# A change to a kernel

A Trainium2 kernel in Tile. Each change is traced through the code before it is run; then its result is given, and at the end why.

## The inputs

The reference program's inputs, by name, type and shape:

~~~text
x: float32 [32, 64, 256]
cond_1024: float32 [32, 256]
L0_cond_W_q: float32 [256, 256]
L0_cond_b_q: float32 [256]
L0_cond_W_kv: float32 [256, 512]
L0_cond_b_kv: float32 [512]
L0_cond_no_op_k: float32 [1, 16, 1, 16]
L0_cond_no_op_v: float32 [1, 16, 1, 16]
L0_cond_W_proj: float32 [256, 256]
L0_cond_b_proj: float32 [256]
L0_ffn_router_w: float32 [256, 8]
L0_ffn_router_b: float32 [8]
L0_ffn_w1: float32 [8, 256, 1024]
L0_ffn_b1: float32 [8, 1024]
L0_ffn_w2: float32 [8, 1024, 256]
L0_ffn_b2: float32 [8, 256]
L1_cond_gate_w: float32 [768, 4]
L1_cond_gate_b: float32 [4]
L1_cond_time_w: float32 [256, 8]
L1_cond_time_b: float32 [8]
L1_cond_ew1: float32 [4, 256, 1024]
L1_cond_eb1: float32 [4, 1024]
L1_cond_ew2: float32 [4, 1024, 256]
L1_cond_eb2: float32 [4, 256]
L1_cond_sw1: float32 [256, 1024]
L1_cond_sb1: float32 [1024]
L1_cond_sw2: float32 [1024, 256]
L1_cond_sb2: float32 [256]
L1_ffn_Wr: float32 [256, 8]
L1_ffn_br: float32 [8]
L1_ffn_W1: float32 [8, 256, 1024]
L1_ffn_b1: float32 [8, 1024]
L1_ffn_W2: float32 [8, 1024, 256]
L1_ffn_b2: float32 [8, 256]
L2_cond_Wx: float32 [256, 256]
L2_cond_Wh: float32 [256, 256]
L2_cond_b: float32 [256]
L2_ffn_Wr: float32 [256, 8]
L2_ffn_W1: float32 [8, 256, 1024]
L2_ffn_b1: float32 [8, 1024]
L2_ffn_W2: float32 [8, 1024, 256]
L2_ffn_b2: float32 [8, 256]
L3_cond_w_q: float32 [256, 256]
L3_cond_b_q: float32 [256]
L3_cond_w_k: float32 [256, 256]
L3_cond_b_k: float32 [256]
L3_cond_w_v: float32 [256, 256]
L3_cond_b_v: float32 [256]
L3_cond_w_o: float32 [256, 256]
L3_cond_b_o: float32 [256]
L3_cond_w_f1: float32 [256, 1024]
L3_cond_b_f1: float32 [1024]
L3_cond_w_f2: float32 [1024, 256]
L3_cond_b_f2: float32 [256]
L3_cond_w_ada: float32 [256, 1536]
L3_cond_b_ada: float32 [1536]
L3_ffn_w_gate: float32 [704, 256]
L3_ffn_w_up: float32 [704, 256]
L3_ffn_w_down: float32 [256, 704]
~~~

## The kernel

This version passes the check below. Parts that the changes do not touch are left out, as marked.

~~~python
import math
from contextlib import ExitStack
import concourse.bass as bass
import concourse.tile as tile
from concourse import mybir
from concourse.masks import make_identity
from concourse._compat import with_exitstack
F32 = mybir.dt.float32
BF16 = mybir.dt.bfloat16
I32 = mybir.dt.int32
U32 = mybir.dt.uint32
AF = mybir.ActivationFunctionType
# ... lines 13 to 16 left out
P = 128
NB = 32
NS = 64
N = NB * NS
NT = N // P
D = 256
DC = D // P
FF = 1024
FC = FF // P
NE = 8
NH = 16
HD = 16
GT = 4
NG = NT // GT
DX = D + NE
GR = 256
# ... lines 33 to 39 left out
class Kernel:
    def __init__(self, ctx, tc, I, out):
        self.ctx, self.tc, self.nc, self.I, self.out = ctx, tc, tc.nc, I, out
# ... lines 43 to 47 left out
        self.dp = pool("tables", 1, space=DRAM)
        self.psa = pool("psum_a", 4, space=PSUM)
        self.psw = pool("psum_w", 2, space=PSUM)
    def bank(self):
        return self.psa.tile([P, 512], F32, name="bank", tag="bank")
# ... lines 53 to 60 left out
    def row_broadcast(self, pool, name, row, width, parts=P, tag=None, engine=None):
        t = pool.tile([parts, width], F32, name=name, tag=tag or name)
        (engine or self.nc.sync).dma_start(t, row.partition_broadcast(parts))
        return t
    def transposed(self, out, srcs):
        ps = self.bank()
# ... lines 67 to 84 left out
    def constants(self):
        nc, cp, I = self.nc, self.cp, self.I
        self.ident = cp.tile([P, P], F32, name="ident")
# ... lines 88 to 92 left out
        self.before = cp.tile([P, P], F32, name="before")
        nc.gpsimd.memset(self.before, 1.0)
        nc.gpsimd.affine_select(self.before, self.before, pattern=[[1, P]], compare_op=ALU.is_gt,
                                fill=0.0, base=0, channel_multiplier=-1)
# ... lines 97 to 110 left out
        iota = cp.tile([P, P], I32, name="iota_i")
        nc.gpsimd.iota(iota, pattern=[[1, P]], base=0, channel_multiplier=0)
        self.iota = cp.tile([P, P], F32, name="iota")
        nc.vector.tensor_copy(self.iota, iota)
        part = cp.tile([P, 1], I32, name="part_i")
        nc.gpsimd.iota(part, pattern=[[0, 1]], base=0, channel_multiplier=1)
        self.part = cp.tile([P, 1], F32, name="part")
# ... lines 118 to 120 left out
        self.bias = {}
        rows = {"a": [("L0_ffn_b1", 64), ("L1_ffn_b1", 64)],
                "b": [("L1_cond_eb1", 32), ("L1_cond_sb1", 8), ("L2_ffn_b1", 64), ("L3_cond_b_f1", 8)]}
        for key, parts in rows.items():
            n = sum(k for _, k in parts)
            r = cp.tile([P, P], F32, name=f"bias_rows_{key}")
            cols = cp.tile([P, P], F32, name=f"bias_cols_{key}")
            at = 0
# ... lines 129 to 144 left out
        ps = self.bank()
# ... lines 146 to 150 left out
    def softmax(self, pool, out, logits, shape, scale=None):
# ... lines 152 to 157 left out
        ex = pool.tile([p, n, k], F32, name="sm_exp")
# ... lines 159 to 179 left out
    def count_before(self, pool, flags, ne=NE):
        nc = self.nc
        ps = self.bank()
# ... lines 183 to 194 left out
    def slots(self, pool, sel, capacity, name):
# ... lines 196 to 225 left out
        ps = self.bank()
# ... lines 227 to 240 left out
        read = self.cp.tile([P, NE * nchunk], I32, name=f"{name}_read")
# ... lines 242 to 245 left out
        add = self.cp.tile([P, NE * nchunk], I32, name=f"{name}_add")
        nc.vector.tensor_copy(add, tok)
        return read, add, nchunk
    def gates(self, pool, CT, w, b, name):
        nc = self.nc
        wr = pool.tile([P, DC, NE], F32, name=f"{name}_w")
        nc.sync.dma_start(wr, w.rearrange("(c p) e -> p c e", p=P))
        ps = self.bank()
        for t in range(NT):
            for c in range(DC):
                nc.tensor.matmul(ps[:, t * NE:(t + 1) * NE], CT[:, c, t * P:(t + 1) * P], wr[:, c, :],
                                 start=(c == 0), stop=(c == DC - 1))
        logits = pool.tile([P, NT, NE], F32, name=f"{name}_l")
        src = ps[:, :NT * NE].rearrange("p (t e) -> p t e", e=NE)
        if b is None:
            nc.vector.tensor_copy(logits, src)
        else:
            br = self.row_broadcast(pool, f"{name}_b", b, NE)
            nc.vector.tensor_tensor(logits, src, br.unsqueeze(1).to_broadcast([P, NT, NE]), ALU.add)
        return logits
    def load_w1(self, src, engine=None):
        w = self.wp.tile([P, DC, FF], F32, name="w1", tag="w1")
        (engine or self.nc.sync).dma_start(w, src.rearrange("(c p) f -> p c f", p=P))
        return w
    def load_w2(self, src, engine=None):
        w = self.wp.tile([P, FC, D], F32, name="w2", tag="w2")
        (engine or self.nc.sync).dma_start(w, src.rearrange("(f p) d -> p f d", p=P))
        return w
    def hidden(self, pool, xT, w1, bias, func, cols):
        nc = self.nc
        h = pool.tile([P, FC, cols], F32, name="hidden", tag="hidden")
        for f in range(FC):
            ps = self.bank()
            for c in range(DC):
                nc.tensor.matmul(ps[:, :cols], w1[:, c, f * P:(f + 1) * P], xT[:, c, :],
                                 start=(c == 0), stop=(c == DC - 1))
            nc.scalar.activation(h[:, f, :cols], ps[:, :cols], func, bias=bias[:, f:f + 1])
        return h
    def project(self, h, w2, at, rows):
        ps = self.bank()
        for f in range(FC):
            self.nc.tensor.matmul(ps[:rows, :D], h[:, f, at:at + rows], w2[:, f, :],
                                  start=(f == 0), stop=(f == FC - 1))
        return ps
    def routed(self, table, acc, read, add, nchunk, capacity, w1s, b1, w2s, b2s, name):
        nc, tc = self.nc, self.tc
        with tc.tile_pool(name=f"{name}_h", bufs=2) as hp, tc.tile_pool(name=f"{name}_g", bufs=2) as gp:
            for e in range(NE):
                w1, w2 = self.load_w1(w1s[e]), self.load_w2(w2s[e])
                b2 = self.row_broadcast(gp, "b2", b2s[e], D)
                xeT = gp.tile([P, DC, nchunk * P], F32, name="xeT")
                chunks = [(c, min(P, capacity - c * P)) for c in range(nchunk)]
                rows_of = []
                for c, rows in chunks:
                    xg = gp.tile([P, DX], F32, name="xg", tag=f"xg{c}")
                    nc.gpsimd.indirect_dma_start(
                        out=xg[:rows], out_offset=None, in_=table,
                        in_offset=bass.IndirectOffsetOnAxis(ap=read[:rows, e * nchunk + c:e * nchunk + c + 1], axis=0),
                        bounds_check=N - 1, oob_is_err=True)
                    rows_of.append(xg)
                    ps = self.bank()
                    for d in range(DC):
                        nc.tensor.transpose(ps[:, d * P:d * P + rows], xg[:rows, d * P:(d + 1) * P],
                                            self.ident[:rows, :rows])
                    self.evacuate(xeT[:, :, c * P:c * P + rows],
                                  ps[:, :D].rearrange("p (d q) -> p d q", q=P)[:, :, :rows])
                h = self.hidden(hp, xeT[:, :, :capacity], w1, b1[:, e * FC:(e + 1) * FC], AF.Gelu, capacity)
                for c, rows in chunks:
                    ps = self.project(h, w2, c * P, rows)
                    y = gp.tile([P, D], F32, name="y", bufs=4)
                    nc.vector.tensor_tensor(y[:rows], ps[:rows, :D], b2[:rows], ALU.add)
                    nc.scalar.activation(y[:rows], y[:rows], AF.Copy, scale=rows_of[c][:rows, D + e:D + e + 1])
                    nc.gpsimd.indirect_dma_start(
                        out=acc,
# ... lines 320 to 326 stand in the diff
        nc.vector.tensor_reduce(cnt, tot, AX.X, ALU.add)
        cnt_i = pool.tile([P, ne], I32, name="cv_cnt_i")
        nc.vector.tensor_scalar(cnt_i, cnt, float(GR - 1), None, ALU.add)
# ... lines 330 to 336 stand in the diff
        base = pool.tile([P, ne], F32, name="cv_base")
        nc.vector.tensor_tensor(base, ends, num, ALU.subtract)
        nc.vector.tensor_scalar(base, base, float(GR), None, ALU.mult)
        slot = pool.tile([P, ne, NT], F32, name="cv_slot")
        nc.vector.tensor_tensor(slot, pos, base.unsqueeze(2).to_broadcast([P, ne, NT]), ALU.add)
        slot_i = pool.tile([P, ne, NT], I32, name="cv_slot_i")
        nc.vector.tensor_copy(slot_i, slot)
# ... lines 344 to 357 stand in the diff
        oh_c = pool.tile(shape, BF16, name="pl_ohc")
        nc.vector.tensor_tensor(oh_c, chunk.unsqueeze(2).to_broadcast(shape),
                                which.unsqueeze(1).to_broadcast(shape), ALU.is_equal)
        give = pool.tile([P, ne, NT, 2, n], BF16, name="pl_give")
        ohv = oh_c.rearrange("p (e t) c -> p e t c", t=NT)
        nc.scalar.mul(give[:, :, :, 1], ohv, self.part)
        for e in range(ne):
            nc.gpsimd.tensor_tensor(
                give[:, e, :, 0], ohv[:, e], self.iota[:, 1:NT + 1].unsqueeze(2).to_broadcast([P, NT, n]), ALU.mult)
        ps = self.bank()
        for e in range(ne):
            oh = pool.tile([P, NT, P], BF16, name="pl_oh", bufs=2)
            nc.vector.tensor_tensor(
                oh, part[:, e, :].unsqueeze(2).to_broadcast([P, NT, P]),
                self.iota.unsqueeze(1).to_broadcast([P, NT, P]), ALU.is_equal)
            for t in range(NT):
                nc.tensor.matmul(ps[:, :2 * n], oh[:, t, :], give[:, e, t].rearrange("p k c -> p (k c)"),
                                 start=(e == 0 and t == 0), stop=(e == ne - 1 and t == NT - 1))
        got = pool.tile([P, 2, n], F32, name="pl_got")
        nc.vector.tensor_copy(got.rearrange("p k c -> p (k c)"), ps[:, :2 * n])
        tok = pool.tile([P, n], F32, name="pl_tok")
        nc.vector.tensor_scalar(tok, got[:, 0], -1.0, float(P), ALU.add, ALU.mult)
        nc.vector.tensor_tensor(tok, tok, got[:, 1], ALU.add)
        add = pool.tile([P, n], F32, name="pl_add")
        nc.vector.tensor_scalar(add, got[:, 0], 0.5, None, ALU.is_lt)
        lift = pool.tile([P, n], F32, name="pl_lift")
        nc.vector.tensor_scalar(lift, self.part.to_broadcast([P, n]), float(N + P), None, ALU.add)
# ... lines 385 to 396 stand in the diff
        nc.vector.tensor_tensor(past, ends.unsqueeze(1).to_broadcast([P, n, ne]),
                                which.unsqueeze(2).to_broadcast([P, n, ne]), ALU.is_le)
# ... lines 399 to 414 stand in the diff
        nc = self.nc
        ev = nc.values_load(expert, engines=[mybir.EngineType.SP], min_val=0, max_val=ne - 1,
                            skip_runtime_bounds_check_because="it is a sum of at most ne - 1 flags, cut at ne - 1")
        w1 = self.load_w1(w1s[bass.ds(ev, 1)].rearrange("e d f -> (e d) f"))
        w2 = self.load_w2(w2s[bass.ds(ev, 1)].rearrange("e f d -> (e f) d"))
        b2 = gp.tile([P, D], F32, name="b2")
        nc.sync.dma_start(b2, b2s[bass.ds(ev, 1)].rearrange("e d -> (e d)").partition_broadcast(P))
# ... lines 422 to 428 stand in the diff
            gate = gp.tile([P, 2, NE], F32, name="gate", tag=f"gate{c}")
            nc.vector.tensor_tensor(gate[:, 0, :ne], xg[:, D:D + ne], one, ALU.mult)
            nc.vector.tensor_reduce(gate[:, 1, 0:1], gate[:, 0, :ne], AX.X, ALU.add)
            rows.append(gate[:, 1, 0:1])
            self.transposed(xeT[:, :, c * P:(c + 1) * P], [xg[:, d * P:(d + 1) * P] for d in range(DC)])
        h = self.hidden(hp, xeT, w1, b1, func, GR)
        for c in range(GR // P):
            ps = self.project(h, w2, c * P, P)
            y = gp.tile([P, D], F32, name="y", bufs=4)
            nc.vector.tensor_tensor(y, ps[:, :D], b2, ALU.add)
            nc.scalar.activation(y, y, AF.Copy, scale=rows[c])
# ... lines 440 to 464 stand in the diff
            most = ne * (N // GR)
            end = nc.values_load(left[0:1, 0:1], min_val=first, max_val=most,
# ... lines 467 to 474 stand in the diff
                    nc.vector.tensor_scalar(at[:, 1:], at[:, 1:], float(half), None, ALU.add)
    def layer0(self):
        nc, tc, I = self.nc, self.tc, self.I
        self.X = self.xp.tile([P, NT, D], F32, name="X", tag="X")
        x_rows = I["x"].rearrange("b s d -> (b s) d").rearrange("(t p) d -> p t d", p=P)
        for g in range(NG):
            nc.sync.dma_start(self.X[:, g * GT:(g + 1) * GT], x_rows[:, g * GT:(g + 1) * GT])
        XT = self.xp.tile([P, DC, N], F32, name="XT", tag="XT")
        self.to_features(XT, self.X)
        C = self.xp.tile([P, NT, DX], F32, name="C", tag="C")
        CT = self.xp.tile([P, DC, N], F32, name="CT", tag="CT")
        table = self.dp.tile([N, DX], F32, name="table0")
        self.acc = acc = self.dp.tile([N + P, D], F32, name="acc")
        self.acc_rows = acc_rows = acc.rearrange("(t p) d -> p t d", p=P)
        nc.scalar.dma_start(acc_rows[:, :NT], self.X)
        nc.scalar.dma_start(acc_rows[:, NT], self.X[:, 0])
        with tc.tile_pool(name="l0c", bufs=1) as kp, tc.tile_pool(name="l0t", bufs=2) as tp:
# ... lines 492 to 497 left out
            bq = self.row_broadcast(kp, "bq", I["L0_cond_b_q"], D)
            bkv = self.row_broadcast(kp, "bkv", I["L0_cond_b_kv"], 2 * D, parts=NB)
            bpr = self.row_broadcast(kp, "bpr", I["L0_cond_b_proj"], D)
            nk = self.row_broadcast(kp, "nk", I["L0_cond_no_op_k"].rearrange("a h b d -> (a h b d)"), D)
            nv = self.row_broadcast(kp, "nv", I["L0_cond_no_op_v"].rearrange("a h b d -> (a h b d)"), D)
            ps = self.bank()
# ... lines 504 to 507 left out
            for g in range(NG):
                kvt = tp.tile([P, GT, 2 * D], F32, name="kvt")
                s = tp.tile([P, GT, 2, NH], F32, name="s")
                for j in range(GT):
                    t = g * GT + j
                    ps = self.wide()
                    for c in range(DC):
                        nc.tensor.matmul(ps[:, :D], XT[:, c, t * P:(t + 1) * P], wq[:, c, :],
# ... lines 516 to 519 left out
                    nc.scalar.copy(kvt[:, j], ps[:, 512:])
# ... lines 521 to 523 left out
                    nc.vector.tensor_reduce(s[:, j].rearrange("p a h -> p (a h)"),
                                            prod.rearrange("p a (h d) -> p (a h) d", d=HD), AX.X, ALU.add)
# ... lines 526 to 533 left out
                at = tp.tile([P, GT, D], F32, name="at", bufs=1)
                at1 = tp.tile([P, GT, D], F32, name="at1", bufs=1)
                shape = [P, GT, NH, HD]
                for j in range(GT):
                    nc.gpsimd.tensor_tensor(
                        at[:, j].rearrange("p (h d) -> p h d", d=HD), nv.rearrange("p (h d) -> p h d", d=HD),
# ... lines 540 to 544 left out
                nc.vector.tensor_tensor(at, at, at1, ALU.add)
                for j in range(GT):
                    t = g * GT + j
                    atT = tp.tile([P, DC, P], F32, name="atT")
                    self.transposed(atT, [at[:, j, c * P:(c + 1) * P] for c in range(DC)])
                    ps = self.bank()
                    for c in range(DC):
                        nc.tensor.matmul(ps[:, :D], atT[:, c, :], wpr[:, c, :], start=(c == 0), stop=(c == DC - 1))
                    nc.vector.tensor_tensor(C[:, t, :D], ps[:, :D], bpr, ALU.add)
        self.to_features(CT, C)
        with tc.tile_pool(name="l0r", bufs=1) as rp:
            gates = self.gates(rp, CT, I["L0_ffn_router_w"], I["L0_ffn_router_b"], "r0")
            dev = self.softmax(rp, C[:, :, D:], gates, [P, NT, NE])
            nc.vector.tensor_scalar(dev, dev, -126.0 * math.log(2.0), None, ALU.max)
            rank = self.ranks(rp, dev, [P, NT, NE])
            nc.scalar.dma_start(table.rearrange("(t p) d -> p t d", p=P), C)
            sel = rp.tile([P, NE, NT], F32, name="sel")
            nc.vector.tensor_scalar(sel, rank.rearrange("p t e -> p e t"), 2.0, None, ALU.is_lt)
            capacity = max(1, math.ceil(N / NE * 1.25))
            read, add, nchunk = self.slots(rp, sel, capacity, "l0")
        self.routed(table, acc, read, add, nchunk, capacity, I["L0_ffn_w1"], self.bias["L0_ffn_b1"],
                    I["L0_ffn_w2"], I["L0_ffn_b2"], "l0f")
        self.X = self.xp.tile([P, NT, D], F32, name="X", tag="X")
        for g in range(NG):
            nc.sync.dma_start(self.X[:, g * GT:(g + 1) * GT], acc_rows[:, g * GT:(g + 1) * GT])
    def layer1(self):
        nc, tc, I = self.nc, self.tc, self.I
        E4 = 4
        seg = NS // 3
        XT = self.xp.tile([P, DC, N], F32, name="XT", tag="XT")
        self.to_features(XT, self.X)
# ... lines 576 to 582 stand in the diff
                a = kp.tile([P, DC * NB], F32, name=f"part{i}")
                nc.vector.tensor_reduce(a, xv[:, :, lo:hi], AX.X, ALU.add)
                parts.append(a)
            head, wrist, rest = parts
            agg = kp.tile([P, 3, DC * NB], F32, name="agg")
            nc.vector.tensor_tensor(agg[:, 1], head, rest, ALU.add)
            nc.vector.tensor_tensor(agg[:, 2], wrist, rest, ALU.add)
            nc.vector.tensor_tensor(agg[:, 0], agg[:, 1], wrist, ALU.add)
            for i, n in enumerate((NS, NS - seg, NS - seg)):
                nc.vector.tensor_scalar(agg[:, i], agg[:, i], 1.0 / n, None, ALU.mult)
            gw = kp.tile([P, 3 * DC, E4], F32, name="gw")
            nc.sync.dma_start(gw, I["L1_cond_gate_w"].rearrange("(c p) e -> p c e", p=P))
            tw = kp.tile([P, DC, 2 * E4], F32, name="tw")
            nc.sync.dma_start(tw, I["L1_cond_time_w"].rearrange("(c p) e -> p c e", p=P))
            gb = self.row_broadcast(kp, "gb", I["L1_cond_gate_b"], E4, parts=NB)
            tb = self.row_broadcast(kp, "tb", I["L1_cond_time_b"], 2 * E4, parts=NB)
            ps = self.bank()
            aggc = agg.rearrange("p i (c b) -> p (i c) b", b=NB)
            for i in range(3 * DC):
                nc.tensor.matmul(ps[:NB, :E4], aggc[:, i], gw[:, i], start=(i == 0), stop=(i == 3 * DC - 1))
            lg = kp.tile([NB, E4], F32, name="lg")
            nc.vector.tensor_tensor(lg, ps[:NB, :E4], gb, ALU.add)
            ps = self.bank()
            for c in range(DC):
                nc.tensor.matmul(ps[:NB, :2 * E4], self.siluT[:, c, :], tw[:, c, :], start=(c == 0), stop=(c == DC - 1))
            mod = kp.tile([NB, 2 * E4], F32, name="mod")
            nc.vector.tensor_tensor(mod, ps[:NB, :2 * E4], tb, ALU.add)
            nc.vector.scalar_tensor_tensor(lg, mod[:, :E4], 1.0, lg, ALU.add, ALU.mult)
            nc.vector.tensor_tensor(lg, lg, mod[:, E4:], ALU.add)
            score = kp.tile([NB, 1, E4], F32, name="score")
            self.softmax(kp, score, lg.unsqueeze(1), [NB, 1, E4])
            rank = self.ranks(kp, score, [NB, 1, E4])
            top = kp.tile([NB, E4], F32, name="top")
            nc.vector.scalar_tensor_tensor(top, rank[:, 0], 2.0, score[:, 0], ALU.is_lt, ALU.mult)
            tot = kp.tile([NB, 1], F32, name="tot")
            nc.vector.tensor_reduce(tot, top, AX.X, ALU.add)
# ... lines 619 to 621 left out
            ps = self.bank()
            for t in range(NT):
                nc.tensor.matmul(ps[:, t * E4:(t + 1) * E4], self.owner[:, t * P:(t + 1) * P], top, start=True, stop=True)
            mask = kp.tile([P, E4], F32, name="mask")
            nc.gpsimd.memset(mask, 1.0)
            half = kp.tile([P, 2, 2], F32, name="half")
            nc.gpsimd.memset(half, 1.0)
            for i, (lo, hi) in enumerate(((seg, 2 * seg), (0, seg))):
                nc.gpsimd.affine_select(half[:, i], half[:, i], pattern=[[-NS, 2]], compare_op=ALU.is_ge,
                                        fill=0.0, base=-lo, channel_multiplier=1)
                nc.gpsimd.affine_select(half[:, i], half[:, i], pattern=[[NS, 2]], compare_op=ALU.is_ge,
                                        fill=0.0, base=hi - 1, channel_multiplier=-1)
# ... lines 634 to 663 stand in the diff
            nc.sync.dma_start(self.X[:, g * GT:(g + 1) * GT], self.acc_rows[:, g * GT:(g + 1) * GT])
    def layer2(self):
        nc, tc, I = self.nc, self.tc, self.I
        table = self.dp.tile([N, DX], F32, name="table2")
        acc, acc_rows = self.acc, self.acc_rows
        XT = self.xp.tile([P, DC, N], F32, name="XT", tag="XT")
        self.to_features(XT, self.X)
        C = self.xp.tile([P, NT, DX], F32, name="C", tag="C")
        HT = self.xp.tile([P, DC, NB, NS], F32, name="HT", tag="CT")
        with tc.tile_pool(name="l2c", bufs=1) as kp:
            wx = kp.tile([P, DC, D], F32, name="wx")
# ... lines 675 to 680 left out
            for s0 in range(0, NS, steps):
                ps = self.wide()
                for m in range(DC):
                    out = ps[:, m * 512:(m + 1) * 512]
                    nc.tensor.matmul(out, b[:, m * P:(m + 1) * P], self.ones_row, start=True, stop=False)
                    for c in range(DC):
                        xs = XT[:, c, :].rearrange("p (b s) -> p s b", s=NS)[:, s0:s0 + steps, :]
                        nc.tensor.matmul(out, wx[:, c, m * P:(m + 1) * P], xs, start=False, stop=(c == DC - 1))
                for s in range(s0, s0 + steps):
                    at = (s - s0) * NB
                    for m in range(DC):
                        for c in range(DC):
                            before = self.condT[:, c, :] if s == 0 else HT[:, c, :, s - 1]
                            nc.tensor.matmul(ps[:, m * 512 + at:m * 512 + at + NB], wh[:, c, m * P:(m + 1) * P],
                                             before, start=False, stop=(c == DC - 1), skip_group_check=True)
                    nc.scalar.activation(HT[:, :, :, s],
                                         ps.rearrange("p (m x) -> p m x", m=DC)[:, :, at:at + NB], AF.Tanh)
        CT = HT.rearrange("p c b s -> p c (b s)")
        for t in range(NT):
            self.transposed(C[:, t, :D].rearrange("p (c q) -> p c q", q=P),
                            [CT[:, c, t * P:(t + 1) * P] for c in range(DC)])
        with tc.tile_pool(name="l2r", bufs=1) as rp:
            logits = self.gates(rp, CT, I["L2_ffn_Wr"], None, "r2")
            self.softmax(rp, C[:, :, D:], logits, [P, NT, NE])
            nc.scalar.dma_start(table.rearrange("(t p) d -> p t d", p=P), C)
            k = max(4, math.ceil(N * 2.0 / NE))
            sel = self.top_tokens(rp, C[:, :, D:], k)
            read, add, nchunk = self.slots(rp, sel, k, "l2")
        self.routed(table, acc, read, add, nchunk, k, I["L2_ffn_W1"], self.bias["L2_ffn_b1"],
                    I["L2_ffn_W2"], I["L2_ffn_b2"], "l2f")
        self.X = self.xp.tile([P, NT, D], F32, name="X", tag="X")
        for g in range(NG):
            nc.sync.dma_start(self.X[:, g * GT:(g + 1) * GT], acc_rows[:, g * GT:(g + 1) * GT])
    def top_tokens(self, pool, scores, k):
# ... lines 715 to 719 left out
        kth = pool.tile([P, NE], I32, name="tk_kth")
        nc.vector.memset(kth, 0)
        trial = pool.tile([P, NE], I32, name="tk_try")
        step = pool.tile([P, NE], I32, name="tk_step")
        flag = pool.tile(full, F32, name="tk_flag")
        cnt = pool.tile([P, NE], F32, name="tk_cnt")
        for bit in range(29, -1, -1):
            nc.vector.tensor_scalar(trial, kth, 1 << bit, None, ALU.bitwise_or)
            nc.vector.tensor_tensor(flag, sc, wide(trial.bitcast(F32)), ALU.is_ge)
            nc.vector.tensor_reduce(cnt, flag, AX.X, ALU.add)
            ps = self.bank()
            nc.tensor.matmul(ps[:, :NE], self.ones, cnt, start=True, stop=True)
            nc.vector.tensor_scalar(step, ps[:, :NE], k - 0.5, float(1 << bit), ALU.is_ge, ALU.mult)
            nc.vector.tensor_tensor(kth, kth, step, ALU.bitwise_or)
        above = pool.tile(full, F32, name="tk_gt")
        nc.vector.tensor_tensor(above, sc, wide(kth.bitcast(F32)), ALU.is_gt)
        nc.vector.tensor_reduce(cnt, above, AX.X, ALU.add)
        ps = self.bank()
        nc.tensor.matmul(ps[:, :NE], self.ones, cnt, start=True, stop=True)
        left = pool.tile([P, NE], F32, name="tk_left")
        nc.vector.tensor_scalar(left, ps[:, :NE], -1.0, float(k), ALU.mult, ALU.add)
        nc.vector.tensor_tensor(flag, sc, wide(kth.bitcast(F32)), ALU.is_equal)
        earlier, _ = self.count_before(pool, flag)
        nc.vector.tensor_tensor(earlier, earlier, wide(left), ALU.is_lt)
# ... lines 744 to 769 stand in the diff
        wide = lambda a: a.unsqueeze(2).to_broadcast(full)
        xs = pool.tile(full, F32, name="em_x")
        nc.vector.tensor_scalar(xs, logits, 0.5, None, ALU.mult)
        mx = pool.tile(one, F32, name="em_max")
        nc.vector.tensor_reduce(mx, xs, AX.X, ALU.max)
        lo = pool.tile(one, F32, name="em_lo")
        nc.vector.tensor_scalar(lo, mx, -1.0, None, ALU.add)
        dm = pool.tile(one, F32, name="em_dm")
        nc.vector.tensor_scalar(dm, mx, -((1.0 / NE) ** 0.5), None, ALU.add)
        nc.vector.tensor_tensor(dm, dm, lo, ALU.subtract)
        mid = pool.tile(one, F32, name="em_mid")
        f_lo = pool.tile(one, F32, name="em_flo")
        f_mid = pool.tile(one, F32, name="em_fmid")
        dev = pool.tile(full, F32, name="em_dev")
        p = pool.tile(full, F32, name="em_p")
        def powers(tau, f):
            nc.vector.tensor_tensor(dev, xs, wide(tau), ALU.subtract)
            nc.vector.scalar_tensor_tensor(p, dev, 0.0, dev, ALU.max, ALU.mult)
            nc.vector.tensor_reduce(f, p, AX.X, ALU.add)
        powers(lo, f_lo)
        nc.vector.tensor_scalar(f_lo, f_lo, -1.0, None, ALU.add)
        for _ in range(25):
            nc.vector.tensor_scalar(dm, dm, 0.5, None, ALU.mult)
            nc.vector.tensor_tensor(mid, lo, dm, ALU.add)
            powers(mid, f_mid)
            nc.vector.scalar_tensor_tensor(f_mid, f_mid, -1.0, f_lo, ALU.add, ALU.mult)
            nc.vector.scalar_tensor_tensor(f_mid, f_mid, 0.0, dm, ALU.is_ge, ALU.mult)
            nc.vector.tensor_tensor(lo, lo, f_mid, ALU.add)
        powers(mid, f_mid)
        nc.vector.reciprocal(f_mid, f_mid)
        nc.vector.tensor_tensor(p, p, wide(f_mid), ALU.mult)
        gate = pool.tile(full, F32, name="em_gate")
        nc.vector.scalar_tensor_tensor(gate, p, 1e-9, p, ALU.is_gt, ALU.mult)
        return gate
    def adaln(self):
        nc, tc, I = self.nc, self.tc, self.I
        self.ada = self.cp.tile([NB, 6 * D], F32, name="ada")
        with tc.tile_pool(name="ada", bufs=1) as kp:
            w = kp.tile([P, DC, 6 * D], F32, name="w_ada")
            nc.sync.dma_start(w, I["L3_cond_w_ada"].rearrange("(c p) f -> p c f", p=P))
            b = self.row_broadcast(kp, "b_ada", I["L3_cond_b_ada"], 6 * D, parts=NB)
            for i in range(3):
                ps = self.bank()
                cols = slice(i * 512, (i + 1) * 512)
                for c in range(DC):
                    nc.tensor.matmul(ps[:NB, :], self.condT[:, c, :], w[:, c, cols], start=(c == 0), stop=(c == DC - 1))
                nc.vector.tensor_tensor(self.ada[:, cols], ps[:NB, :], b[:, cols], ALU.add)
            for i in (1, 4):
                cols = self.ada[:, i * D:(i + 1) * D]
                nc.vector.tensor_scalar(cols, cols, 1.0, None, ALU.add)
    def ada_rows(self, t, i, n):
        ps = self.bank()
# ... lines 822 to 831 left out
        nc.vector.tensor_reduce(sc, blocks(src), AX.X, ALU.max, apply_absolute_value=True)
# ... lines 833 to 852 left out
    def fp4_weights(self):
        nc, tc, I = self.nc, self.tc, self.I
# ... lines 855 to 860 left out
        with tc.tile_pool(name="fp4w", bufs=1) as kp, tc.tile_pool(name="fp4t", bufs=1) as tp:
# ... lines 862 to 875 left out
            for r in range(DC):
# ... lines 877 to 880 left out
                for k in range(KC):
                    rows = min(P, KF - k * P)
# ... lines 883 to 997 left out
    def layer3_attention(self, Y):
        nc, tc, I = self.nc, self.tc, self.I
        HC = NH // DC
        with tc.tile_pool(name="l3k", bufs=1) as kp, tc.tile_pool(name="l3t", bufs=2) as tp:
# ... lines 1002 to 1009 left out
            of = kp.tile([P, HC], F32, name="of")
# ... lines 1011 to 1026 left out
            for g in range(NG):
# ... lines 1028 to 1054 left out
                for j in range(GT):
# ... lines 1056 to 1075 left out
                    ex = tp.tile(shape, F32, name="ex")
# ... lines 1077 to 1128 left out
    def layer3_ffn(self, Y, w1, w2):
        nc, tc, I = self.nc, self.tc, self.I
        with tc.tile_pool(name="l3f", bufs=1) as kp, tc.tile_pool(name="l3ft", bufs=2) as tp:
            b2 = self.row_broadcast(kp, "b2", I["L3_cond_b_f2"], D)
            b1 = self.bias["L3_cond_b_f1"]
# ... lines 1134 to 1162 left out
    def layer3_glu(self, Y):
        nc, tc = self.nc, self.tc
        KF, KC = self.KF, self.KC
        half = KF // 2
        out = self.out.rearrange("b s d -> (b s) d")
        with tc.tile_pool(name="l3g", bufs=2) as tp:
            for t in range(NT):
# ... lines 1170 to 1174 left out
                for i in range(2):
                    cols = slice(i * half, (i + 1) * half)
# ... lines 1177 to 1185 left out
                for k0 in range(0, KC, 3):
                    ps = self.bank()
                    for k in range(k0, k0 + 3):
                        rows = min(P, KF - k * P)
                        nc.tensor.transpose(ps[:rows, (k - k0) * P:(k - k0 + 1) * P], hq[:, k * P:k * P + rows], self.ident)
                    for k in range(k0, k0 + 3):
                        rows = min(P, KF - k * P)
                        self.evacuate(hT[:rows, k], ps[:rows, (k - k0) * P:(k - k0 + 1) * P])
                ps = self.wide()
                for k in range(KC):
                    rows = min(P, KF - k * P)
# ... lines 1197 to 1200 left out
    def layer3(self):
        I = self.I
        w1, w2 = self.load_w1(I["L3_cond_w_f1"]), self.load_w2(I["L3_cond_w_f2"])
# ... lines 1204 to 1238 left out
~~~

## The check

Each version is built for the chip and then run in the instruction-level simulator with its race detector on. The run must end, and the outputs must be finite and agree with the reference within bounds. A version can fail by a data race, a semaphore race, a deadlock, NaN or inf, wrong values, a read of memory that it has not written, or a refusal by the build. The simulator fills memory that was never written with NaN and refuses most reads of bytes that still belong to an earlier tile. Tile gives a tile its slot at its first write; tiles of one tag take their slots in the order in which the code first writes them, while other ready work may be reordered; a deadlock over slots is found when the kernel is built.

## Change 1, to the kernel above

~~~diff
--- before.py
+++ after.py
@@ -320,7 +320,7 @@
                         out_offset=bass.IndirectOffsetOnAxis(ap=add[:rows, e * nchunk + c:e * nchunk + c + 1], axis=0),
                         in_=y[:rows], in_offset=None, bounds_check=N + P - 1, oob_is_err=True,
                         compute_op=ALU.add)
-    def cover(self, pool, sel, ne):
+    def cover(self, rp, pool, sel, ne):
         nc = self.nc
         pos, tot = self.count_before(pool, sel, ne)
         cnt = pool.tile([P, ne], F32, name="cv_cnt")
@@ -330,7 +330,7 @@
         nc.vector.tensor_scalar(cnt_i, cnt_i, GR.bit_length() - 1, None, ALU.logical_shift_right)
         num = pool.tile([P, ne], F32, name="cv_num")
         nc.vector.tensor_copy(num, cnt_i)
-        ends = self.rp.tile([P, ne], F32, name="cv_ends")
+        ends = rp.tile([P, ne], F32, name="cv_ends")
         nc.vector.tensor_copy(ends[:, 0:1], num[:, 0:1])
         for e in range(1, ne):
             nc.vector.tensor_tensor(ends[:, e:e + 1], ends[:, e - 1:e], num[:, e:e + 1], ALU.add)
@@ -344,14 +344,14 @@
         part_i = pool.tile([P, ne, NT], I32, name="cv_part_i")
         nc.vector.tensor_scalar(part_i, slot_i, P - 1, None, ALU.bitwise_and)
         nc.vector.tensor_scalar(slot_i, slot_i, 7, None, ALU.logical_shift_right)
-        part = self.rp.tile([P, ne, NT], F32, name="cv_part")
+        part = rp.tile([P, ne, NT], F32, name="cv_part")
         nc.vector.tensor_copy(part, part_i)
-        chunk = self.rp.tile([P, ne * NT], F32, name="cv_chunk")
+        chunk = rp.tile([P, ne * NT], F32, name="cv_chunk")
         nc.vector.tensor_copy(chunk, slot_i.rearrange("p e t -> p (e t)"))
         nc.vector.scalar_tensor_tensor(part, part, 1.0, sel, ALU.add, ALU.mult)
         nc.vector.tensor_scalar(part, part, -1.0, None, ALU.add)
         return part, chunk, ends
-    def places(self, pool, part, chunk, ne, which):
+    def places(self, rp, pool, part, chunk, ne, which):
         nc = self.nc
         n = which.shape[-1]
         shape = [P, ne * NT, n]
@@ -385,12 +385,12 @@
         nc.vector.tensor_tensor(add, add, lift, ALU.mult)
         nc.vector.tensor_tensor(add, add, tok, ALU.add)
         nc.vector.tensor_scalar(tok, tok, 0.0, None, ALU.max)
-        read_i = self.rp.tile([P, n], I32, name="pl_read_i")
+        read_i = rp.tile([P, n], I32, name="pl_read_i")
         nc.vector.tensor_copy(read_i, tok)
-        add_i = self.rp.tile([P, n], I32, name="pl_add_i")
+        add_i = rp.tile([P, n], I32, name="pl_add_i")
         nc.vector.tensor_copy(add_i, add)
         return read_i, add_i
-    def group_experts(self, pool, ends, b1, ne, which):
+    def group_experts(self, rp, pool, ends, b1, ne, which):
         nc = self.nc
         n = which.shape[-1]
         past = pool.tile([P, n, ne], F32, name="ge_past")
@@ -399,16 +399,16 @@
         ex = pool.tile([P, n], F32, name="ge_ex")
         nc.vector.tensor_reduce(ex, past, AX.X, ALU.add)
         nc.vector.tensor_scalar(ex, ex, float(ne - 1), None, ALU.min)
-        ex_i = self.rp.tile([P, n], I32, name="ge_ex_i")
+        ex_i = rp.tile([P, n], I32, name="ge_ex_i")
         nc.vector.tensor_copy(ex_i, ex)
-        one = self.rp.tile([P, n, ne], F32, name="ge_one")
+        one = rp.tile([P, n, ne], F32, name="ge_one")
         nc.vector.tensor_tensor(one, ex.unsqueeze(2).to_broadcast([P, n, ne]),
                                 self.iota[:, :ne].unsqueeze(1).to_broadcast([P, n, ne]), ALU.is_equal)
         full = [P, n, FC, ne]
         mul = pool.tile(full, F32, name="ge_mul")
         nc.vector.tensor_tensor(mul, one.unsqueeze(2).to_broadcast(full),
                                 b1.rearrange("p (e f) -> p f e", f=FC).unsqueeze(1).to_broadcast(full), ALU.mult)
-        cols = self.rp.tile([P, n, FC], F32, name="ge_cols")
+        cols = rp.tile([P, n, FC], F32, name="ge_cols")
         nc.vector.tensor_reduce(cols, mul, AX.X, ALU.add)
         return ex_i, one, cols
     def group(self, hp, gp, table, acc, read, add, expert, one, b1, func, w1s, w2s, b2s, ne):
@@ -422,7 +422,7 @@
         xeT = gp.tile([P, DC, GR], F32, name="xeT")
         rows = []
         for c in range(GR // P):
-            xg = gp.tile([P, DX], F32, name="xg", tag=f"xg{c}")
+            xg = gp.tile([P, D + ne], F32, name="xg", tag=f"xg{c}")
             nc.gpsimd.indirect_dma_start(
                 out=xg, out_offset=None, in_=table,
                 in_offset=bass.IndirectOffsetOnAxis(ap=read[:, c:c + 1], axis=0), bounds_check=N - 1, oob_is_err=True)
@@ -440,25 +440,26 @@
             nc.gpsimd.indirect_dma_start(
                 out=acc, out_offset=bass.IndirectOffsetOnAxis(ap=add[:, c:c + 1], axis=0),
                 in_=y, in_offset=None, bounds_check=N + P - 1, oob_is_err=True, compute_op=ALU.add)
-    def chosen(self, sel, ne, table, acc, func, w1s, b1, w2s, b2s, first, name):
+    def prepare(self, rp, pool, sel, ne, b1, first):
+        nc = self.nc
+        half = GR // P
+        part, chunk, ends = self.cover(rp, pool, sel, ne)
+        ex, one, cols = self.group_experts(rp, pool, ends, b1, ne, self.iota[:, :first])
+        read, add = self.places(rp, pool, part, chunk, ne, self.iota[:, :first * half])
+        left = rp.tile([P, 1], I32, name="left")
+        rest = pool.tile([P, 1], F32, name="rest")
+        nc.vector.tensor_scalar(rest, ends[:, ne - 1:ne], float(first), None, ALU.max)
+        nc.vector.tensor_copy(left, rest)
+        at = rp.tile([P, half + 1], F32, name="at")
+        nc.vector.memset(at[:, 0:1], float(first))
+        for c in range(half):
+            nc.vector.memset(at[:, c + 1:c + 2], float(first * half + c))
+        return part, chunk, ends, ex, one, cols, read, add, left, at
+    def chosen(self, rp, plan, ne, table, acc, func, w1s, b1, w2s, b2s, first, name):
         nc, tc = self.nc, self.tc
         half = GR // P
-        with ExitStack() as stack:
-            self.rp = stack.enter_context(tc.tile_pool(name=f"{name}_r", bufs=1))
-            with tc.tile_pool(name=f"{name}_p", bufs=1) as pool:
-                part, chunk, ends = self.cover(pool, sel, ne)
-                ex, one, cols = self.group_experts(pool, ends, b1, ne, self.iota[:, :first])
-                read, add = self.places(pool, part, chunk, ne, self.iota[:, :first * half])
-                left = self.rp.tile([P, 1], I32, name="left")
-                rest = pool.tile([P, 1], F32, name="rest")
-                nc.vector.tensor_scalar(rest, ends[:, ne - 1:ne], float(first), None, ALU.max)
-                nc.vector.tensor_copy(left, rest)
-                at = self.rp.tile([P, half + 1], F32, name="at")
-                nc.vector.memset(at[:, 0:1], float(first))
-                for c in range(half):
-                    nc.vector.memset(at[:, c + 1:c + 2], float(first * half + c))
-            hp = stack.enter_context(tc.tile_pool(name=f"{name}_h", bufs=2))
-            gp = stack.enter_context(tc.tile_pool(name=f"{name}_g", bufs=2))
+        part, chunk, ends, ex, one, cols, read, add, left, at = plan
+        with tc.tile_pool(name=f"{name}_h", bufs=2) as hp, tc.tile_pool(name=f"{name}_g", bufs=2) as gp:
             for g in range(first):
                 self.group(hp, gp, table, acc, read[:, g * half:(g + 1) * half], add[:, g * half:(g + 1) * half],
                            ex[0:1, g:g + 1], one[:, g], cols[:, g], func, w1s, w2s, b2s, ne)
@@ -467,8 +468,8 @@
                                  skip_runtime_bounds_check_because="a count of groups, at least first")
             with tc.For_i(first, end, 1):
                 with tc.tile_pool(name=f"{name}_q", bufs=1) as pool:
-                    ex, one, cols = self.group_experts(pool, ends, b1, ne, at[:, 0:1])
-                    read, add = self.places(pool, part, chunk, ne, at[:, 1:])
+                    ex, one, cols = self.group_experts(pool, pool, ends, b1, ne, at[:, 0:1])
+                    read, add = self.places(pool, pool, part, chunk, ne, at[:, 1:])
                     self.group(hp, gp, table, acc, read, add, ex[0:1, 0:1], one[:, 0], cols[:, 0],
                                func, w1s, w2s, b2s, ne)
                     nc.vector.tensor_scalar(at[:, 0:1], at[:, 0:1], 1.0, None, ALU.add)
@@ -576,7 +577,20 @@
         CX = self.xp.tile([P, NT, DX], F32, name="C", tag="C")
         C = CX[:, :, :D]
         CT = self.xp.tile([P, DC, N], F32, name="CT", tag="CT")
-        with tc.tile_pool(name="l1h", bufs=2) as hp, tc.tile_pool(name="l1", bufs=1) as kp:
+        table = self.dp.tile([N, D + E4], F32, name="table_x")
+        nc.scalar.dma_start(table[:, :D].rearrange("(t p) d -> p t d", p=P), self.X)
+        accc = self.dp.tile([N + P, D], F32, name="acc_c")
+        first = 15
+        with ExitStack() as outer:
+            rp = outer.enter_context(tc.tile_pool(name="l1s", bufs=1))
+            zero = rp.tile([P, D], F32, name="zero")
+            nc.gpsimd.memset(zero, 0.0)
+            nc.scalar.dma_start(accc.rearrange("(t p) d -> p t d", p=P),
+                                zero.unsqueeze(1).to_broadcast([P, NT + 1, D]))
+            sb2 = self.row_broadcast(rp, "sb2", I["L1_cond_sb2"], D)
+            stack = ExitStack()
+            hp = stack.enter_context(tc.tile_pool(name="l1h", bufs=2))
+            kp = stack.enter_context(tc.tile_pool(name="l1", bufs=1))
             parts = []
             xv = XT.rearrange("p c (b s) -> p (c b) s", s=NS)
             for i, (lo, hi) in enumerate(((0, seg), (seg, 2 * seg), (2 * seg, NS))):
@@ -634,30 +648,47 @@
             off = kp.tile([P, 2], F32, name="off")
             nc.vector.tensor_reduce(off, half, AX.X, ALU.add)
             nc.vector.tensor_tensor(mask[:, 1:3], mask[:, 1:3], off, ALU.subtract)
-            coef = kp.tile([P, NT, E4 + 1], F32, name="coef")
-            nc.vector.memset(coef[:, :, E4:], 1.0)
-            nc.vector.tensor_tensor(coef[:, :, :E4], ps[:, :NT * E4].rearrange("p (t e) -> p t e", e=E4),
+            coef = rp.tile([P, NT, E4], F32, name="coef")
+            nc.vector.tensor_tensor(coef, ps[:, :NT * E4].rearrange("p (t e) -> p t e", e=E4),
                                     mask.unsqueeze(1).to_broadcast([P, NT, E4]), ALU.mult)
-            b2 = kp.tile([E4 + 1, D], F32, name="b2")
-            nc.sync.dma_start(b2[:E4], I["L1_cond_eb2"])
-            nc.sync.dma_start(b2[E4:E4 + 1], I["L1_cond_sb2"].unsqueeze(0))
-            self.weighted_biases(kp, C, coef, b2, E4 + 1)
-            for e in range(E4 + 1):
-                shared = e == E4
-                w1 = self.load_w1(I["L1_cond_sw1"] if shared else I["L1_cond_ew1"][e])
-                w2 = self.load_w2(I["L1_cond_sw2"] if shared else I["L1_cond_ew2"][e])
-                b1 = self.bias["L1_cond_sb1"] if shared else self.bias["L1_cond_eb1"][:, e * FC:(e + 1) * FC]
-                self.dense(hp, XT, w1, b1, AF.Gelu_apprx_tanh, w2, C, coef[:, :, e:e + 1])
+            nc.scalar.dma_start(table[:, D:D + E4].rearrange("(t p) e -> p t e", p=P), coef)
+            sel = kp.tile([P, E4, NT], F32, name="sel")
+            nc.vector.tensor_scalar(sel, coef.rearrange("p t e -> p e t"), 0.0, None, ALU.is_gt)
+            plan = self.prepare(rp, kp, sel, E4, self.bias["L1_cond_eb1"], first)
+            def shared(g, w1, w2):
+                h = self.hidden(hp, XT[:, :, g * GR:(g + 1) * GR], w1, self.bias["L1_cond_sb1"],
+                                AF.Gelu_apprx_tanh, GR)
+                for j in range(GR // P):
+                    ps = self.project(h, w2, j * P, P)
+                    nc.vector.tensor_tensor(C[:, g * GR // P + j], ps[:, :D], sb2, ALU.add)
+            w1, w2 = self.load_w1(I["L1_cond_sw1"]), self.load_w2(I["L1_cond_sw2"])
+            for g in range(N // GR // 2):
+                shared(g, w1, w2)
+            stack.close()
+            hp = outer.enter_context(tc.tile_pool(name="l1i", bufs=2))
+            self.chosen(rp, plan, E4, table, accc, AF.Gelu_apprx_tanh, I["L1_cond_ew1"],
+                        self.bias["L1_cond_eb1"], I["L1_cond_ew2"], I["L1_cond_eb2"], first, "l1c")
+            w1, w2 = self.load_w1(I["L1_cond_sw1"]), self.load_w2(I["L1_cond_sw2"])
+            rows = accc.rearrange("(t p) d -> p t d", p=P)
+            for i, g in enumerate((*range(N // GR // 2, N // GR), *range(N // GR // 2))):
+                if i < N // GR // 2:
+                    shared(g, w1, w2)
+                part = hp.tile([P, GR // P, D], F32, name="part")
+                tiles = slice(g * GR // P, (g + 1) * GR // P)
+                nc.sync.dma_start(part, rows[:, tiles])
+                nc.vector.tensor_tensor(C[:, tiles], C[:, tiles], part, ALU.add)
         self.to_features(CT, C)
-        with tc.tile_pool(name="l1g", bufs=1) as kp:
-            logits = self.gates(kp, CT, I["L1_ffn_Wr"], I["L1_ffn_br"], "r1")
-            gate = self.entmax(kp, logits)
-            nc.vector.tensor_copy(CX[:, :, D:], gate)
-            table = self.dp.tile([N, DX], F32, name="table1")
-            nc.scalar.dma_start(table.rearrange("(t p) d -> p t d", p=P), CX)
-            sel = kp.tile([P, NE, NT], F32, name="sel")
-            nc.vector.tensor_scalar(sel, gate.rearrange("p t e -> p e t"), 0.0, None, ALU.is_gt)
-            self.chosen(sel, NE, table, self.acc, AF.Relu, I["L1_ffn_W1"], self.bias["L1_ffn_b1"],
+        table = self.dp.tile([N, DX], F32, name="table1")
+        with tc.tile_pool(name="l1r", bufs=1) as rp:
+            with tc.tile_pool(name="l1g", bufs=1) as kp:
+                logits = self.gates(kp, CT, I["L1_ffn_Wr"], I["L1_ffn_br"], "r1")
+                gate = self.entmax(kp, logits)
+                nc.vector.tensor_copy(CX[:, :, D:], gate)
+                nc.scalar.dma_start(table.rearrange("(t p) d -> p t d", p=P), CX)
+                sel = kp.tile([P, NE, NT], F32, name="sel")
+                nc.vector.tensor_scalar(sel, gate.rearrange("p t e -> p e t"), 0.0, None, ALU.is_gt)
+                plan = self.prepare(rp, kp, sel, NE, self.bias["L1_ffn_b1"], 14)
+            self.chosen(rp, plan, NE, table, self.acc, AF.Relu, I["L1_ffn_W1"], self.bias["L1_ffn_b1"],
                         I["L1_ffn_W2"], I["L1_ffn_b2"], 14, "l1f")
         self.X = self.xp.tile([P, NT, D], F32, name="X", tag="X")
         for g in range(NG):
@@ -744,26 +775,6 @@
         nc.vector.tensor_tensor(flag, flag, earlier, ALU.mult)
         nc.vector.tensor_tensor(above, above, flag, ALU.add)
         return above
-    def weighted_biases(self, pool, acc, coef, b, k, add=False):
-        nc = self.nc
-        for t in range(NT):
-            ps = self.bank()
-            nc.tensor.transpose(ps[:k, :P], coef[:, t, :], self.ident)
-            cT = pool.tile([NE, P], F32, name="coefT", bufs=2)
-            nc.scalar.copy(cT[:k], ps[:k, :P])
-            ps = self.bank()
-            nc.tensor.matmul(ps[:, :D], cT[:k], b, start=True, stop=True)
-            if add:
-                nc.vector.tensor_tensor(acc[:, t], acc[:, t], ps[:, :D], ALU.add)
-            else:
-                nc.vector.tensor_copy(acc[:, t], ps[:, :D])
-    def dense(self, hp, xT, w1, b1, func, w2, acc, coef):
-        for g in range(NG):
-            h = self.hidden(hp, xT[:, :, g * 512:(g + 1) * 512], w1, b1, func, 512)
-            for j in range(GT):
-                t = g * GT + j
-                ps = self.project(h, w2, j * P, P)
-                self.nc.vector.scalar_tensor_tensor(acc[:, t], ps[:, :D], coef[:, t], acc[:, t], ALU.mult, ALU.add)
     def entmax(self, pool, logits):
         nc = self.nc
         full, one = [P, NT, NE], [P, NT]
~~~

### Trace

1. Hunks in order.
- `cover`, `places`, `group_experts`: an `rp` argument replaces `self.rp`. Tags `cv_ends`, `cv_part`, `cv_chunk`, `pl_read_i`, `pl_add_i`, `ge_ex_i`, `ge_one`, `ge_cols`.
- `group`: `xg` becomes `[P, D + ne]`, tags `xg0`, `xg1`.
- `prepare` is split out of `chosen` and returns ten tiles.
- `chosen`: takes `plan`, opens `_h` and `_g`; its `For_i` body passes `pool` as both pools.
- `layer1` start: DRAM `table_x` [2048, 260] and `acc_c` [2176, 256]; `first = 15`; pools `l1s`, `l1h`, `l1`; tiles `zero`, `sb2`.
- `layer1` middle: `coef` [P, 16, 4] in `rp`, `sel`, `plan`, `shared`, pool `l1i`, and a loop adding `accc` rows into `C`.
- `layer1` end: `table1`, pools `l1r` and `l1g`, `prepare` then `chosen`.
- `weighted_biases` and `dense` are removed.

2. Pool nesting. `outer` opens `l1s`; `stack` opens `l1h`, then `l1`. `stack.close()` pops `l1`, then `l1h`. Next come `l1i`, then `l1c_h` and `l1c_g`, which close before `outer` does. Every close is last-in, first-out. Does any tile of `l1` outlive it? `coef` and `sb2` come from `rp`. In the plan, `part`, `chunk`, `ends`, `ex`, `one`, `cols`, `read`, `add`, `left` and `at` are all `rp.tile(...)`. Only `rest`, `sel` and the temporaries sit in `kp`, and their last readers are inside `prepare`. The suspicion closes on `left = rp.tile([P, 1], I32, name="left")` and its siblings.

3. Slots with `bufs=1`. In `l1s` each tag is taken once, since `prepare` runs once per `rp`. Within the loop, `places(pool, pool, ...)` takes `pl_read_i` and `pl_add_i` from `l1c_q`, once per body. Their names differ from `pl_tok`, `pl_add` and `pl_lift`, so no tag is shared by two tiles that live together. In `kp`, names such as `part0` and `half` differ from the printed `cv_`, `ge_` and `pl_` names. `rest` is a Python name for tile `part2`, so tag `rest` is new. The tags inside `count_before` and `softmax` are left out.

4. `table_x` rows. The first DMA writes columns 0..255 from `X`: destination view [128, 16, 256], row pitch 260 elements. The second writes columns 256..259 from `coef` [128, 16, 4]. Together they cover all 2048 × 260 elements. `group` reads a row into `xg` [P, 260]; with the old width of 264 the row would not match, and `D + ne` = 260 does. For `l1f`, `ne` = 8 gives 264, equal to `table1`. The gate reads `xg[:, D:D + ne]` times `one` [P, 4]. All of it is written.

5. Does the gather see both writes? The Trainium skill says that two DMAs on one queue are not ordered in completion and that a completion semaphore must be waited on. Both tables are Tile DRAM tiles, so each access becomes a tracked dependency and the gather waits for both. The same holds for `accc`: the zero fill over 17 × 128 = 2176 rows, the accumulating scatters, then `nc.sync.dma_start(part, rows[:, tiles])`. The fill has a repeated source and a destination that names each element once, which the skill allows.

6. Duplicate indices inside one accumulate DMA would lose additions. Groups are 256 slots of one expert and a chunk is 128 of them, so a token occurs at most once. An empty slot gives `got` = 0, `tok` = (0 − 1)·128 = −128, and `lift` = p + 2048 + 128, so `add` = 2048 + p, distinct for each partition. The maximum is 2175 = `N + P - 1`, inside `acc_c`. `read` is cut to 0. Bounds hold.

7. Group counts. Each expert takes at most 2048 tokens, so 8 groups; `most` = 4 · 8 = 32. `rest` = max(ends[3], 15), so `left` lies in 15..32, matching `min_val=first`. Group g = 0: `ex` = number of ends ≤ 0, an expert with tokens. Group 14, when ends[3] were 12: the count is 4, cut to 3; every slot is empty and goes to the spare rows. First loop trip: `at` = [15, 30, 31], which continues after `self.iota[:, :30]` (0..29). Next trip: [16, 32, 33]. Last possible: [31, 62, 63]. Chunk indices reach 63. No group is skipped or repeated.

8. Shapes with `ne` = 4, n = 30. `oh_c` is [P, 64, 30]; `give` is [P, 4, 16, 2, 30]; the matmul moves 60 columns, within one bank. `b1.rearrange("p (e f) -> p f e", f=FC)` needs 32 columns; `L1_cond_eb1` has 32 rows, hence 32 columns. `self.iota[:, :first]` is 15 of 128. All legal. `sel` reads a rearranged `coef` on VectorE in SBUF, also legal.

9. Selection. `coef` is `top` passed through an owner matmul, times `mask`. Unchosen experts give exact zeros; masked ones give 1 − 1 = 0. `is_gt` 0 drops exactly the terms that contributed zero before. `ps` of the owner matmul is consumed by `coef` before `prepare` takes banks. The normalisation at 619 to 621 is left out and unchanged.

10. Formula. Before: Σ coef·(h·w2) plus coef·b2, with shared weight 1. After: `y` = (project + b2)·gate scattered by add, plus `project + sb2` for shared. Equal up to fp32 order. `zero` makes the initial accumulator 0, so no residual is counted in; the old `C` started from the biases alone as well.

11. `shared` coverage: g = 0..3 before `chosen` writes C tiles 0..7. The later loop visits 4, 5, 6, 7, 0, 1, 2, 3; for i < 4 it calls `shared(4..7)`, writing tiles 8..15 before adding `part`. At i = 4, g = 0 adds onto tiles 0..1, written earlier. Each tile is written once and added once. `XT` stays live, and `w1`, `w2` are reloaded after the loop, so no handle is held across other loads of their tags.

12. Could slots deadlock? The first `w1`/`w2` have their last reader in `shared(3)`, traced before `chosen` requests more. `hidden` in `l1i` rotates over two slots, each released after `project`. `part` uses two slots, released by the add. Four banks serve one `ps` at a time. No cycle appears.

13. Space. `hidden` drops from 16384 to 8192 bytes per slot in `l1h`, freeing 16384, while `kp` gains about 24 KiB of plan temporaries (`give` 7680, `oh_c` 3840, `pl_oh` 8192 among them). During `chosen`, `l1i` adds 16384 + 4096 beside `l1c_h` 16384, the `_g` tiles near 14 KiB and the loop pool. The `wp` and `cp` totals are left out, so the sum against 208 KiB cannot be formed. This risk stays open.

14. Removed code. `weighted_biases` and `dense` have no printed caller after the change, and `self.rp` has no printed reader. `table1` is allocated before `l1r` and written by the full `CX`, whose D columns come from step 11 and gate columns from `tensor_copy(CX[:, :, D:], gate)`.

15. Weighing. No printed line gives a race, an unwritten read or a wrong index. The riskiest new access is the read of `accc` rows after the dynamic loop, closed by the tracked DRAM tile (step 5) and the unique scatter indices of step 6. The remaining risks are unseen space and a close selection in layer 2 flipped by rounding. The forecast is that the version passes.

Verdict before the run: it passes the check (chance of passing: 80 in 100).

### Result

The version passed the check. It also gave the right result on a Trainium2 chip.

## Why change 1 passed

A near version produced NaN or inf:

~~~text
NonfiniteError: table_x_2269 has 512 nan elements, 1.5151515151515151% of the runs that the gather moves
~~~

From that version to this one:

~~~diff
--- before.py
+++ after.py
@@ -423,5 +423,5 @@
         rows = []
         for c in range(GR // P):
-            xg = gp.tile([P, DX], F32, name="xg", tag=f"xg{c}")
+            xg = gp.tile([P, D + ne], F32, name="xg", tag=f"xg{c}")
             nc.gpsimd.indirect_dma_start(
                 out=xg, out_offset=None, in_=table,
@@ -578,5 +578,5 @@
         C = CX[:, :, :D]
         CT = self.xp.tile([P, DC, N], F32, name="CT", tag="CT")
-        table = self.dp.tile([N, DX], F32, name="table_x")
+        table = self.dp.tile([N, D + E4], F32, name="table_x")
         nc.scalar.dma_start(table[:, :D].rearrange("(t p) d -> p t d", p=P), self.X)
         accc = self.dp.tile([N + P, D], F32, name="acc_c")
@@ -776,24 +776,4 @@
         nc.vector.tensor_tensor(above, above, flag, ALU.add)
         return above
-    def weighted_biases(self, pool, acc, coef, b, k, add=False):
-        nc = self.nc
-        for t in range(NT):
-            ps = self.bank()
-            nc.tensor.transpose(ps[:k, :P], coef[:, t, :], self.ident)
-            cT = pool.tile([NE, P], F32, name="coefT", bufs=2)
-            nc.scalar.copy(cT[:k], ps[:k, :P])
-            ps = self.bank()
-            nc.tensor.matmul(ps[:, :D], cT[:k], b, start=True, stop=True)
-            if add:
-                nc.vector.tensor_tensor(acc[:, t], acc[:, t], ps[:, :D], ALU.add)
-            else:
-                nc.vector.tensor_copy(acc[:, t], ps[:, :D])
-    def dense(self, hp, xT, w1, b1, func, w2, acc, coef):
-        for g in range(NG):
-            h = self.hidden(hp, xT[:, :, g * 512:(g + 1) * 512], w1, b1, func, 512)
-            for j in range(GT):
-                t = g * GT + j
-                ps = self.project(h, w2, j * P, P)
-                self.nc.vector.scalar_tensor_tensor(acc[:, t], ps[:, :D], coef[:, t], acc[:, t], ALU.mult, ALU.add)
     def entmax(self, pool, logits):
         nc = self.nc
~~~

The easiest place to break was the new DRAM table. Two DMAs fill it: `table[:, :D]` from `self.X` and `table[:, D:D + E4]` from `coef`. Each row gets 256 + 4 = 260 elements. The table is `[N, D + E4]`, also 260 wide, and the gather tile is `[P, D + ne]`. With `ne` = 4 that is 260, so every gathered element has been written.

The near version kept `DX` = 264 for both. Its last four columns were written by nothing, and `out=xg, ... in_=table` moved whole rows. One gather of 128 rows moves 128 · 264 = 33792 elements, of which 128 · 4 = 512 were never written. 512 / 33792 is 1.51515%, the message's figure exactly.

Later code reads only `xg[:, D:D + ne]` and the first `D` columns, so those four columns entered no arithmetic. The gather itself was refused. The rule comes from the check, which fills unwritten memory with NaN, and from the message, which counts what "the gather moves".

In `l1f`, `ne` = 8 gives 264. There `table1` is written whole from `CX`, whose gate columns come from `tensor_copy(CX[:, :, D:], gate)`, so the narrower expression changes nothing.

The trace in hindsight. The forecast was right. Step 4 decided it: it added up the two writes to 260 columns, matched them with the table and with `D + ne`, and checked 264 for `l1f`. It did not say that a 264-wide table would fail at the gather. Step 13 left the space total open because the `wp` and `cp` sums are not printed; the pass settles that it fits. Step 3 left the tags inside `count_before` and `softmax` open, and the pass shows no failing clash. Step 15's doubt about a rounding flip in layer 2 did not occur on the check's inputs.

To carry over. When a DRAM table is filled by several partial-column DMAs and then gathered by whole rows, add up the written columns and compare them with the table's width and the gather tile's width, including columns that no compute instruction reads.
